# Attention stage: reordering of the software pipeline within a period on the Scalar, Tensor and Vector engines

A Trainium2 kernel in raw Bass, reviewed for correctness before it was run.

## The reference

~~~python
import numpy as np
import jax
import jax.numpy as jnp
def _softmax(x, axis=-1):
    return jax.nn.softmax(x, axis=axis)
def _gelu(x):
    return jax.nn.gelu(x, approximate=True)
def _silu(x):
    return jax.nn.silu(x)
def _sigmoid(x):
    return jax.nn.sigmoid(x)
def _layernorm(x, axis=-1, eps=1e-05):
    m = jnp.mean(x, axis=axis, keepdims=True)
    v = jnp.var(x, axis=axis, keepdims=True)
    return (x - m) / jnp.sqrt(v + eps)
def _scatter_add(tgt, idx, src, axis=0):
    return tgt.at[idx].add(src)
def _segment_sum(src, seg, n):
    return jax.ops.segment_sum(src, seg, n)
kernel_name = 'mk_gnn_ffn_d2_gnn_r8_587a0b'
def setup_inputs(seed: int=0):
    np.random.seed(seed)
    _w = jnp.asarray
    def _rec_inputs():
        import jax
        import jax.numpy as jnp
        _gk = jax.random.key(seed)
        x = -0.0003713 + 1 * jax.random.normal(jax.random.fold_in(_gk, 1), (6250, 256), jnp.float32)
        src = jax.random.randint(jax.random.fold_in(_gk, 2), (200000,), 0, 6250, jnp.int32)
        dst = jax.random.randint(jax.random.fold_in(_gk, 3), (200000,), 0, 6250, jnp.int32)
        _o = jnp.argsort(dst, stable=True)
        src = src[_o]
        dst = dst[_o]
        edge_weight = -7.32377e-05 + 0.176746 * jax.random.normal(jax.random.fold_in(_gk, 13), (200000,), jnp.float32)
        return (x, src, dst, edge_weight)
    x, src, dst, edge_weight = _rec_inputs()
    def _L0_gnn_setup():
        import jax, jax.numpy as jnp
        import numpy as np
        N_NODES = 6250
        NNZ = 200000
        D_FEAT = 256
        key = jax.random.key(seed)
        k_x, k_v, k_r, k_c = jax.random.split(key, 4)
        x = jax.random.normal(k_x, (N_NODES, D_FEAT), dtype=jnp.float32)
        std = 1.0 / np.sqrt(NNZ / N_NODES)
        values = jax.random.normal(k_v, (NNZ,), dtype=jnp.float32) * std
        row = jax.random.randint(k_r, (NNZ,), 0, N_NODES, dtype=jnp.int64)
        col = jax.random.randint(k_c, (NNZ,), 0, N_NODES, dtype=jnp.int64)
        return {'x': x, 'values': values, 'row': row, 'col': col}
    _L0_gnn_all = _L0_gnn_setup()
    _L0_gnn_in = {k: v for k, v in _L0_gnn_all.items() if k in ()}
    del _L0_gnn_all
    def _L0_ffn_setup():
        import math
        import jax, jax.numpy as jnp
        import numpy as np
        CAPACITY_FACTOR = 1.25
        TOP_K = 2
        LN_EPS = 1e-05
        def _layer_norm(x, gamma, beta):
            mu = jnp.mean(x, axis=-1, keepdims=True)
            var = jnp.var(x, axis=-1, keepdims=True)
            return (x - mu) * jax.lax.rsqrt(var + LN_EPS) * gamma + beta
        key = jax.random.key(seed)
        ks = jax.random.split(key, 4)
        B, S, D, F, E = (8, 512, 256, 512, 8)
        x = jax.random.normal(ks[0], (B, S, D), dtype=jnp.float32)
        Wr = jax.random.normal(ks[1], (D, E), dtype=jnp.float32) / np.sqrt(D)
        br = jnp.zeros((E,), jnp.float32)
        W1 = jax.random.normal(ks[2], (E, D, F), dtype=jnp.float32) / np.sqrt(D)
        b1 = jnp.zeros((E, F), jnp.float32)
        W2 = jax.random.normal(ks[3], (E, F, D), dtype=jnp.float32) / np.sqrt(F)
        b2 = jnp.zeros((E, D), jnp.float32)
        gamma = jnp.ones((D,), jnp.float32)
        beta = jnp.zeros((D,), jnp.float32)
        return {'x': x, 'Wr': Wr, 'br': br, 'W1': W1, 'b1': b1, 'W2': W2, 'b2': b2, 'gamma': gamma, 'beta': beta}
    _L0_ffn_all = _L0_ffn_setup()
    _L0_ffn_in = {k: v for k, v in _L0_ffn_all.items() if k in ('Wr', 'br', 'W1', 'b1', 'W2', 'b2', 'gamma', 'beta')}
    del _L0_ffn_all
    def _L1_gnn_setup():
        import jax, jax.numpy as jnp
        import numpy as np
        N, IN_DIM, OUT_DIM, HEADS, E = (6250, 256, 256, 4, 100000)
        HEAD_DIM = OUT_DIM // HEADS
        NEG_SLOPE = 0.2
        key = jax.random.key(seed)
        k = jax.random.split(key, 6)
        h = jax.random.normal(k[0], (N, IN_DIM), dtype=jnp.float32)
        edge_index = jax.random.randint(k[1], (2, E), 0, N, dtype=jnp.int32)
        W = jax.random.normal(k[2], (OUT_DIM, IN_DIM), dtype=jnp.float32) * (1.0 / np.sqrt(IN_DIM))
        b = jnp.zeros((OUT_DIM,), dtype=jnp.float32)
        a_src = jax.random.normal(k[3], (HEADS, HEAD_DIM), dtype=jnp.float32) * (1.0 / np.sqrt(HEAD_DIM))
        a_dst = jax.random.normal(k[4], (HEADS, HEAD_DIM), dtype=jnp.float32) * (1.0 / np.sqrt(HEAD_DIM))
        return {'h': h, 'edge_index': edge_index, 'W': W, 'b': b, 'a_src': a_src, 'a_dst': a_dst}
    _L1_gnn_all = _L1_gnn_setup()
    _L1_gnn_in = {k: v for k, v in _L1_gnn_all.items() if k in ('W', 'b', 'a_src', 'a_dst')}
    del _L1_gnn_all
    def _L1_ffn_setup():
        import jax, jax.numpy as jnp
        import numpy as np
        B, T, D, H, L = (16, 512, 256, 256, 2)
        def _lstm(x, W_ih, W_hh, b_ih, b_hh):
            x_proj = jnp.einsum('btd,gd->btg', x, W_ih) + b_ih + b_hh
            h0 = jnp.zeros((x.shape[0], W_hh.shape[1]), x.dtype)
            c0 = jnp.zeros_like(h0)
            def step(carry, xp):
                h, c = carry
                gates = xp + h @ W_hh.T
                i, f, g, o = jnp.split(gates, 4, axis=-1)
                c = jax.nn.sigmoid(f) * c + jax.nn.sigmoid(i) * jnp.tanh(g)
                h = jax.nn.sigmoid(o) * jnp.tanh(c)
                return ((h, c), h)
            _, hs = jax.lax.scan(step, (h0, c0), jnp.swapaxes(x_proj, 0, 1))
            return jnp.swapaxes(hs, 0, 1)
        key = jax.random.key(seed)
        ks = jax.random.split(key, 9)
        s = 1.0 / np.sqrt(H)
        u = lambda k, shape: jax.random.uniform(k, shape, jnp.float32, -s, s)
        return {'x': jax.random.normal(ks[0], (B, T, D), jnp.float32), 'W_ih': u(ks[1], (4 * H, D)), 'W_hh': u(ks[2], (4 * H, H)), 'b_ih': u(ks[3], (4 * H,)), 'b_hh': u(ks[4], (4 * H,)), 'W_lin': u(ks[5], (L, H)), 'b_lin': u(ks[6], (L,)), 'fw_att': jnp.full((1, H), 0.001, jnp.float32), 'bw_att': jnp.full((1, H), 0.001, jnp.float32)}
    _L1_ffn_all = _L1_ffn_setup()
    _L1_ffn_in = {k: v for k, v in _L1_ffn_all.items() if k in ('W_ih', 'W_hh', 'b_ih', 'b_hh', 'W_lin', 'b_lin', 'fw_att', 'bw_att')}
    del _L1_ffn_all
    return {'x': x, 'src': src, 'dst': dst, 'edge_weight': edge_weight, 'L0_ffn_Wr': _L0_ffn_in['Wr'], 'L0_ffn_br': _L0_ffn_in['br'], 'L0_ffn_W1': _L0_ffn_in['W1'], 'L0_ffn_b1': _L0_ffn_in['b1'], 'L0_ffn_W2': _L0_ffn_in['W2'], 'L0_ffn_b2': _L0_ffn_in['b2'], 'L0_ffn_gamma': _L0_ffn_in['gamma'], 'L0_ffn_beta': _L0_ffn_in['beta'], 'L1_gnn_W': _L1_gnn_in['W'], 'L1_gnn_b': _L1_gnn_in['b'], 'L1_gnn_a_src': _L1_gnn_in['a_src'], 'L1_gnn_a_dst': _L1_gnn_in['a_dst'], 'L1_ffn_W_ih': _L1_ffn_in['W_ih'], 'L1_ffn_W_hh': _L1_ffn_in['W_hh'], 'L1_ffn_b_ih': _L1_ffn_in['b_ih'], 'L1_ffn_b_hh': _L1_ffn_in['b_hh'], 'L1_ffn_W_lin': _L1_ffn_in['W_lin'], 'L1_ffn_b_lin': _L1_ffn_in['b_lin'], 'L1_ffn_fw_att': _L1_ffn_in['fw_att'], 'L1_ffn_bw_att': _L1_ffn_in['bw_att']}
def reference(x, src, dst, edge_weight, L0_ffn_Wr, L0_ffn_br, L0_ffn_W1, L0_ffn_b1, L0_ffn_W2, L0_ffn_b2, L0_ffn_gamma, L0_ffn_beta, L1_gnn_W, L1_gnn_b, L1_gnn_a_src, L1_gnn_a_dst, L1_ffn_W_ih, L1_ffn_W_hh, L1_ffn_b_ih, L1_ffn_b_hh, L1_ffn_W_lin, L1_ffn_b_lin, L1_ffn_fw_att, L1_ffn_bw_att):
    import jax
    import jax.numpy as jnp
    def _L0_gnn_ref(x, values, row, col):
        import jax, jax.numpy as jnp
        import numpy as np
        N_NODES = 6250
        NNZ = 200000
        D_FEAT = 256
        msgs = values[:, None] * x[col]
        out = jax.ops.segment_sum(msgs, row, num_segments=N_NODES)
        return out
    def _L0_ffn_ref(x, Wr, br, W1, b1, W2, b2, gamma, beta):
        import math
        import jax, jax.numpy as jnp
        import numpy as np
        CAPACITY_FACTOR = 1.25
        TOP_K = 2
        LN_EPS = 1e-05
        def _layer_norm(x, gamma, beta):
            mu = jnp.mean(x, axis=-1, keepdims=True)
            var = jnp.var(x, axis=-1, keepdims=True)
            return (x - mu) * jax.lax.rsqrt(var + LN_EPS) * gamma + beta
        B, S, D = x.shape
        E = Wr.shape[1]
        N = B * S
        K = TOP_K
        logits = jnp.mean(x, axis=1) @ Wr + br
        routing_weights = jax.nn.softmax(logits, axis=-1)
        capacity = float(math.ceil(N * CAPACITY_FACTOR / E))
        expected_loads = routing_weights.sum(axis=0) * (N / B)
        scale = jnp.where(expected_loads > capacity, capacity / expected_loads, 1.0)
        routing_weights = jax.nn.softmax(routing_weights * scale, axis=-1)
        rw_tok = jnp.broadcast_to(routing_weights[:, None, :], (B, S, E)).reshape(N, E)
        top_w, top_i = jax.lax.top_k(rw_tok, K)
        top_w = jax.nn.softmax(top_w, axis=-1)
        xf = x.reshape(N, D)
        h = jax.nn.gelu(jnp.einsum('nd,edf->enf', xf, W1) + b1[:, None, :], approximate=False)
        y = jnp.einsum('enf,efd->end', h, W2) + b2[:, None, :]
        w_dense = jnp.zeros((N, E), x.dtype).at[jnp.arange(N)[:, None], top_i].add(top_w)
        out = jnp.einsum('ne,end->nd', w_dense, y).reshape(B, S, D)
        out = _layer_norm(out + x, gamma, beta)
        return out
    def _L1_gnn_ref(h, edge_index, W, b, a_src, a_dst):
        import jax, jax.numpy as jnp
        import numpy as np
        N, IN_DIM, OUT_DIM, HEADS, E = (6250, 256, 256, 4, 100000)
        HEAD_DIM = OUT_DIM // HEADS
        NEG_SLOPE = 0.2
        idx_i, idx_j = (edge_index[0], edge_index[1])
        Wh = (h @ W.T + b).reshape(N, HEADS, HEAD_DIM)
        alpha_src = jnp.einsum('nhd,hd->nh', Wh, a_src)
        alpha_dst = jnp.einsum('nhd,hd->nh', Wh, a_dst)
        e = jax.nn.leaky_relu(alpha_src[idx_i] + alpha_dst[idx_j], NEG_SLOPE)
        m = jax.ops.segment_max(e, idx_i, num_segments=N)
        ex = jnp.exp(e - m[idx_i])
        denom = jax.ops.segment_sum(ex, idx_i, num_segments=N)
        att = ex / denom[idx_i]
        out = jax.ops.segment_sum(att[:, :, None] * Wh[idx_j], idx_i, num_segments=N)
        return out.reshape(N, OUT_DIM)
    def _L1_ffn_ref(x, W_ih, W_hh, b_ih, b_hh, W_lin, b_lin, fw_att, bw_att):
        import jax, jax.numpy as jnp
        import numpy as np
        B, T, D, H, L = (16, 512, 256, 256, 2)
        def _lstm(x, W_ih, W_hh, b_ih, b_hh):
            x_proj = jnp.einsum('btd,gd->btg', x, W_ih) + b_ih + b_hh
            h0 = jnp.zeros((x.shape[0], W_hh.shape[1]), x.dtype)
            c0 = jnp.zeros_like(h0)
            def step(carry, xp):
                h, c = carry
                gates = xp + h @ W_hh.T
                i, f, g, o = jnp.split(gates, 4, axis=-1)
                c = jax.nn.sigmoid(f) * c + jax.nn.sigmoid(i) * jnp.tanh(g)
                h = jax.nn.sigmoid(o) * jnp.tanh(c)
                return ((h, c), h)
            _, hs = jax.lax.scan(step, (h0, c0), jnp.swapaxes(x_proj, 0, 1))
            return jnp.swapaxes(hs, 0, 1)
        lstm_out = _lstm(x, W_ih, W_hh, b_ih, b_hh)
        logits = jnp.einsum('bth,lh->btl', lstm_out, W_lin) + b_lin
        g = jax.lax.stop_gradient(jnp.argmax(logits, axis=-1).astype(lstm_out.dtype))[..., None]
        w = g * lstm_out
        inc = jnp.cumsum(w, axis=1)
        prefix = inc - w
        suffix = inc[:, -1:, :] - inc
        return 2.0 * lstm_out + prefix * fw_att + suffix * bw_att
    edge_index = jnp.stack([src, dst])
    x = x + _L0_gnn_ref(_layernorm(x, axis=-1), edge_weight, src, dst)
    x = x + _L0_ffn_ref(_layernorm(x, axis=-1)[None], L0_ffn_Wr, L0_ffn_br, L0_ffn_W1, L0_ffn_b1, L0_ffn_W2, L0_ffn_b2, L0_ffn_gamma, L0_ffn_beta)[0]
    x = x + _L1_gnn_ref(_layernorm(x, axis=-1), edge_index, L1_gnn_W, L1_gnn_b, L1_gnn_a_src, L1_gnn_a_dst)
    x = x + _L1_ffn_ref(_layernorm(x, axis=-1)[None], L1_ffn_W_ih, L1_ffn_W_hh, L1_ffn_b_ih, L1_ffn_b_hh, L1_ffn_W_lin, L1_ffn_b_lin, L1_ffn_fw_att, L1_ffn_bw_att)[0]
    return x
_drawn_inputs = setup_inputs
def setup_inputs(seed=0):
    import zlib
    import numpy as np
    out = dict(_drawn_inputs(seed))
    spreads = {'L0_ffn_br': (0.0, 0.1),
     'L0_ffn_b1': (0.0, 0.42),
     'L0_ffn_b2': (0.0, 0.269),
     'L0_ffn_gamma': (1.0, 0.2),
     'L0_ffn_beta': (0.0, 0.1),
     'L1_gnn_b': (0.0, 0.1),
     'L1_ffn_fw_att': (0.0010000000474974513, 0.6),
     'L1_ffn_bw_att': (0.0010000000474974513, 0.6)}
    factors = {'L0_ffn_Wr': 64.0,
     'L1_ffn_b_ih': 3.063,
     'L1_ffn_b_hh': 2.837,
     'L1_ffn_W_lin': 5.968,
     'L1_gnn_a_src': 2.669,
     'L1_ffn_b_lin': 3.526}
    for name, (base, spread) in spreads.items():
        noise = np.random.default_rng([zlib.crc32(name.encode()), seed]).standard_normal(out[name].shape)
        drawn = base * np.exp(spread * noise) if base else spread * noise
        out[name] = jnp.asarray(drawn.astype(out[name].dtype))
    for name, factor in factors.items():
        out[name] = (out[name] * factor).astype(out[name].dtype)
    return out
~~~

## The kernel before

This version passed the check below.

Parts that the change does not touch are left out, as marked.

~~~python
from contextlib import ExitStack
import concourse.bass as bass
from concourse import mybir
F32 = mybir.dt.float32
BF16 = mybir.dt.bfloat16
I32 = mybir.dt.int32
ALU = mybir.AluOpType
ACT = mybir.ActivationFunctionType
AX = mybir.AxisListType
ds = bass.ds
P = 128
N = 6250
D = 256
E = 200000
NB = -(-N // P)
NP = NB * P
TAIL = N - (NB - 1) * P
GB = 7
NG = NB // GB
GN = GB * P
HEADS = 4
HD = D // HEADS
EP = P
EF = E // P
ER = E - EF * P
EC = EF + 1
U = 16
HU = U // 2
GU = 4
GPT = U // GU
UP = U // 2
NI = -(-((E - NB) // (2 * P) + NB) // UP) * U
TURNS = NI // U
RF = 3
SU = 20
WAYS = 5
BIG = float(2 ** 100)
PARTS3 = 3
RW = D + HEADS + HEADS * PARTS3 // 2
RING = 4
HALVES = NI // HU
BODIES = HALVES // RING
HP = HU // 2
EPS = 1e-5
NEXP, FF = 8, 512
FC = FF // P
CAP = float(-(-N * 5 // (4 * NEXP)))
LU = 5
def own_wait(eng, g):
    eng.sem_inc(g["waits_carried"][eng.engine.name], 1)
def pair_blocks(nc, g, engine, i, k0, n):
    return nc.values_load_multi_w_load_instructions(
        g["BI"][0:1, ds(i * UP + k0, n)], [engine], min_val=0, max_val=NB,
        skip_runtime_bounds_check_because="a number of blocks counted on the chip, at most NB")[1]
def layer_norm_group(dve, nc, g, rows, out, t, base, i):
    step, mv, root, rstd, tmp = t["step"], t["mv"], t["root"], t["rstd"], t["tmp"]
# ... lines 57 to 83 left out
LN_STEPS = 3 * GB + 6
LN_VE = 2 * GB + 1
# ... lines 86 to 115 left out
def stage_scatter(nc, sb, sem, g):
    SH = SU // 2
    per = SU // WAYS
    FULL = EC // SU
    REST = EC - FULL * SU
    PARTS = g["parts"]
    ITS, PARTS = PARTS, len(PARTS)
    START = [sum(ITS[:c]) for c in range(PARTS)]
    W = max(ITS) * SU
    ROOT_AT = 5
    DB = 18
# ... lines 127 to 407 left out
def stage_aggregate(nc, sb, sem, g):
# ... lines 409 to 414 left out
    with nc.Block() as block:
# ... lines 416 to 440 left out
        def _(dve):
            def picks(i, h):
                dve.wait_ge(summed, i * UP + (h + 1) * (UP // 2))
                for u in range(h * HU, (h + 1) * HU):
# ... lines 445 to 448 left out
            def adds(i, h):
                blocks = pair_blocks(nc, g, mybir.EngineType.DVE, i, h * UP // 2, UP // 2)
                for n, b in enumerate(blocks):
                    k = h * UP // 2 + n
                    dve.wait_ge(summed, i * UP + (UP + k + 1))
                    dve.wait_ge(added, i * UP + (UP + k))
                    nc.vector.tensor_tensor(g["X"][:, ds(b, 1), :], g["X"][:, ds(b, 1), :], sums[k], ALU.add).then_inc(added, 1)
            nc.vector.memset(free[:, 1:2], 0.0).then_inc(added, UP)
            picks(0, 0)
            with dve.Fori(0, TURNS) as i:
                picks(i, 1)
                adds(i, 0)
                picks(i + 1, 0)
                adds(i, 1)
def stage_experts(nc, sb, sem, g):
# ... lines 464 to 651 left out
def stage_heads(nc, sb, sem, g):
    W = D + 2 * HEADS
# ... lines 654 to 658 left out
    V = D + HEADS
    g["rows"] = nc.dram_tensor("row_table", (NP, RW), F32, kind="Internal").ap()
# ... lines 661 to 666 left out
    AHEAD = 4
    STEPS = 3 * GB + 5
    with nc.Block() as block:
# ... lines 670 to 696 left out
        def _(pe):
# ... lines 698 to 708 left out
            for i in range(NG):
                pe.wait_ge(copied, 4 * (i + 1))
                for u in range(GB):
# ... lines 712 to 716 left out
                    m.then_inc(whole, 1)
                    if u == AHEAD and i + 1 < NG:
                        turn(i + 1)
        @block.scalar
# ... lines 721 to 784 left out
                normalise(i + 1, lambda k: evacuate(i, range(0, 3)))
                evacuate(i, range(3, GB))
            evacuate(NG - 1, range(GB))
def stage_maxima(nc, sb, sem, g):
    pool_ = g["ADE"][:, :, :].rearrange("p n h -> p (n h)")
    a = RING * HU * P
    b = a + HU * HEADS * (HD + 1)
    g["pick"] = pool_[:, 0:a].rearrange("p (r u s) -> p r u s", r=RING, u=HU)
    g["msg0"] = pool_[:, a:b].rearrange("p (u h d) -> p u h d", u=HU, h=HEADS)
    g["ident4"] = pool_[:, b:b + HEADS * P // 2].bitcast(BF16).rearrange("p (h e) -> p h e", h=HEADS)
    g["pen"] = g["EW"][:, 0:HU * P].bitcast(BF16).rearrange("p (r u s) -> p r u s", r=2, u=HU)
    g["FL"] = g["BW"][:, 0:HALVES * (HP + 1)].rearrange("p (h k) -> p h k", k=HP + 1)
    changed = sb("mx_changed", [P, NI // 2])
    step = sem("mx_step")
    with nc.Block() as block:
        @block.vector
        def _(dve):
            n = [0]
            def link(ins):
                n[0] += 1
                ins.then_inc(step, 1)
                dve.wait_ge(step, n[0])
            pairs = g["BW"][:, 0:NI:2]
            link(nc.vector.memset(changed[:, 0:1], 0.0))
            link(nc.vector.tensor_tensor(changed[:, 1:NI // 2], pairs[:, 1:NI // 2], pairs[:, 0:NI // 2 - 1], ALU.not_equal))
            link(nc.vector.tensor_scalar(g["FL"][:, :, 1:HP + 1], changed[:, :].rearrange("p (h k) -> p h k", k=HP), -BIG, None, ALU.mult))
            link(nc.vector.memset(g["FL"][:, :, 0:1], -BIG))
            for k in range(HEADS):
                link(nc.vector.tensor_copy(g["ident4"][:, k, :], g["ident"][:, :]))
def stage_attend(nc, sb, sem, g):
    W = D + HEADS
    MV = 2
    K3 = HU * PARTS3 * HEADS
    idx = sb("at_idx", [P, RING, HU], I32)
    rows = sb("at_rows", [P, RING, HU, RW])
    pick, pen, ident4 = g["pick"], g["pen"], g["ident4"]
    pick_t = sb("at_pick_t", [P, HU, P])
    alpha = sb("at_alpha", [P, 2, HU, PARTS3 * HEADS], BF16)
    alpha_t = sb("at_alpha_t", [K3, 2, P], BF16)
    spread = sb("at_spread", [K3, HU * HEADS], BF16)
    reset = sb("at_reset", [P, 2, HEADS, HP + 1])
    best = sb("at_best", [P, 2, HEADS, HP + 1])
    most = sb("at_most", [P, 2, HEADS, HP + 1])
    sums_m = sb("at_sums_m", [P, 2, HEADS, HP])
    node = sb("at_node", [P, 2, 3, HEADS, HP])
    drop = sb("at_drop", [P, 2, HEADS, HP])
    fade = sb("at_fade", [P, 2, HEADS, HP])
    z = sb("at_z", [P, 2, HU, HEADS])
    msg = [g["msg0"], sb("at_msg", [P, HU, HEADS, HD + 1])[:, :, :, :]]
    free = sb("at_free", [1, 2])
    staged, picked, penned, gathered, adt_out, adt, maxed, reduced, carried, placed_as, stepped, faded = (sem("at_" + n) for n in (
        "staged", "picked", "penned", "gathered", "adt_out", "adt", "maxed", "reduced", "carried", "placed_as", "stepped", "faded"))
    turned, tcopied, ea_done, soft, exped, messaged, messaged_act, summed, scaled, added, consts = (sem("at_" + n) for n in (
        "turned", "tcopied", "ea_done", "soft", "exped", "messaged", "messaged_act", "summed", "scaled", "added", "consts"))
    ps = g["ps"]
    tp, side = ps[4], ps[5]
    ea = [side[:, h * HU * 2 * HEADS:(h + 1) * HU * 2 * HEADS] for h in range(2)]
    alpha_ps = side[0:K3, 256:256 + P]
    sums = [ps[6], ps[7]]
    got0 = 16 * GU * TURNS
    NODE = 6
    FREE_BANKS = 2
    def at(i, r, per, k):
        return i * (RING * per) + (r * per + k)
    def there(i, r):
        return not isinstance(i, int) or 0 <= i * RING + r < HALVES
    def landed(eng, i, r):
        eng.wait_ge(g["got"][r % RING], i * (16 * HU) + (r // RING) * (16 * HU) + (got0 + 16 * HU))
    def blocks_of(engine, i, r):
        return nc.values_load_multi_w_load_instructions(
            g["BI"][0:1, ds(i * (RING * HP) + r * HP, HP)], [engine], min_val=0, max_val=NB,
            skip_runtime_bounds_check_because="a number of blocks counted on the chip, at most NB")[1]
    with nc.Block() as block:
        @block.gpsimd
        def _(pool):
            def gather(i, r):
                pool.wait_ge(staged, at(i, r, 1, 1))
                if not isinstance(i, int):
                    pool.wait_ge(messaged, at(i, r, 1, 1 - RING))
                    pool.wait_ge(messaged_act, at(i, r, 1, 1 - RING))
                own_wait(pool, g)
                for u in range(HU):
                    pool.indirect_dma_start(rows[:, r, u, :], None, g["rows"],
                                            bass.IndirectOffsetOnAxis(ap=idx[:, r, u:u + 1], axis=0)).then_inc(g["got"][r], 16)
            for r in range(RING):
                gather(0, r)
            with pool.Fori(1, BODIES) as i:
                for r in range(RING):
                    gather(i, r)
        @block.scalar
        def _(act):
            def stage_index(i, r):
                nc.scalar.copy(idx[:, r % RING, :], g["DST"][:, ds(i * (RING * HU) + r * HU, HU)]).then_inc(staged, 1)
            def gather_alpha(i, r):
                landed(act, i, r)
                nc.scalar.copy(alpha[:, r % 2, :, :], rows[:, r % RING, :, D + HEADS:RW].bitcast(BF16)).then_inc(gathered, 1)
            def copy_alpha(i, r):
                act.wait_ge(adt_out, at(i, r, 1, 1))
                nc.scalar.copy(alpha_t[:, r % 2, :], alpha_ps).then_inc(adt, 1)
            def carry(i, r):
                act.wait_ge(stepped, at(i, r, NODE, 1))
                nc.scalar.copy(best[:, (r + 1) % 2, :, 0], most[:, r % 2, :, HP]).then_inc(carried, 1)
            def fading(i, r):
                act.wait_ge(stepped, at(i, r, NODE, NODE))
                if there(i, r - 2):
                    act.wait_ge(scaled, at(i, r - 2, HP, HP))
                nc.scalar.activation(fade[:, r % 2, :, :], drop[:, r % 2, :, :], ACT.Exp).then_inc(faded, 1)
            def alpha_src(i, r):
                blocks = blocks_of(mybir.EngineType.Activation, i, r)
                nc.scalar.copy(reset[:, r % 2, :, :], g["FL"][:, ds(i * RING + r, 1), :].to_broadcast([P, HEADS, HP + 1]))
                for k in range(HP):
                    m = nc.scalar.copy(node[:, r % 2, 0, :, k], g["AS"][:, ds(blocks[k], 1), 0:HEADS].rearrange("p a h -> p (a h)"))
                m.then_inc(placed_as, 1)
            def exponentials(i, r):
                act.wait_ge(soft, at(i, r, 4, 4))
                if there(i, r - 2):
                    act.wait_ge(summed, at(i, r - 2, HP, HP))
                nc.scalar.activation(msg[r % 2][:, :, :, HD], z[:, r % 2, :, :], ACT.Exp).then_inc(exped, 1)
            def messages(i, r):
                landed(act, i, r)
                act.wait_ge(exped, at(i, r, 1, 1))
                for u in range(MV, HU):
                    for k in range(HEADS):
                        m = nc.scalar.activation(msg[r % 2][:, u, k, 0:HD], rows[:, r % RING, u, k * HD:(k + 1) * HD], ACT.Copy,
                                                 scale=msg[r % 2][:, u, k, HD:HD + 1])
                m.then_inc(messaged_act, 1)
            def penalties(i, r):
                for q in range(2):
                    act.wait_ge(picked, at(i, r, 2, q + 1))
                    nc.scalar.activation(pen[:, r % 2, 4 * q:4 * q + 4, :].rearrange("p u s -> p (u s)"),
                                         pick[:, r % RING, 4 * q:4 * q + 4, :].rearrange("p u s -> p (u s)"),
                                         ACT.Copy, scale=BIG, bias=-BIG).then_inc(penned, 1)
            def copy_turned(i, r):
                for q in range(2):
                    act.wait_ge(turned, at(i, r, 2, q + 1))
                    nc.scalar.activation(pick_t[:, 4 * q:4 * q + 4, :].rearrange("p u e -> p (u e)"), tp[:, :], ACT.Copy,
                                         scale=1.0 / BIG, bias=1.0).then_inc(tcopied, 1)
            def period(i, r):
                if there(i, r - 1):
                    gather_alpha(i, r - 1)
                    copy_alpha(i, r - 1)
                if there(i, r - 2):
                    carry(i, r - 2)
                    fading(i, r - 2)
                if there(i, r - 1):
                    alpha_src(i, r - 1)
                if there(i, r - 2):
                    exponentials(i, r - 2)
                    messages(i, r - 2)
                if there(i, r + 2):
                    stage_index(i, r + 2)
                if there(i, r):
                    penalties(i, r)
                if there(i, r - 1):
                    copy_turned(i, r - 1)
            act.wait_ge(consts, 1)
            for r in range(2):
                stage_index(0, r)
            for r in range(RING):
                period(0, r)
            with act.Fori(1, BODIES - 1) as i:
                for r in range(RING):
                    period(i, r)
            for r in range(RING):
                period(BODIES - 1, r)
            for r in range(3):
                period(BODIES, r)
        @block.tensor
        def _(pe):
            def turn_alpha(i, r):
                pe.wait_ge(gathered, at(i, r, 1, 1))
                if there(i, r - 1):
                    pe.wait_ge(adt, at(i, r - 1, 1, 1))
                nc.tensor.matmul(alpha_ps, alpha[:, r % 2, :, :].rearrange("p u k -> p (u k)"), ident4[:, 0, :], start=True, stop=True).then_inc(adt_out, 1)
            def masked(i, r, k):
                pe.wait_ge(penned, at(i, r, 2, k // 2 + 1))
                pe.wait_ge(adt, at(i, r, 1, 1))
                pe.wait_ge(reduced, at(i, r, HP, k - 1) + FREE_BANKS)
                for u in (2 * k, 2 * k + 1):
                    bank = ps[2 * (k % 2) + u % 2]
                    nc.tensor.matmul(bank[:, :], pen[:, r % 2, u, :], ident4.rearrange("p h e -> p (h e)"), start=True, stop=False)
                    for h in range(HEADS):
                        c = u * HEADS + h
                        m = nc.tensor.matmul(bank[:, h * P:(h + 1) * P], spread[:, c:c + 1].to_broadcast([K3, P]), alpha_t[:, r % 2, :],
                                             start=False, stop=h == HEADS - 1)
                m.then_inc(maxed, 1)
            def turns(i, r):
                for q in range(2):
                    if q > 0 or there(i, r - 1):
                        pe.wait_ge(tcopied, at(i, r, 2, q))
                    pe.wait_ge(penned, at(i, r, 2, q + 1))
                    for n in range(4):
                        m = nc.tensor.matmul(tp[:, n * P:(n + 1) * P], pen[:, r % 2, 4 * q + n, :], ident4[:, 0, :], start=True, stop=True)
                    m.then_inc(turned, 1)
            def scores(i, r):
                pe.wait_ge(tcopied, at(i, r, 2, 2))
                pe.wait_ge(stepped, at(i, r, NODE, 4))
                for u in range(HU):
                    m = nc.tensor.matmul(ea[r % 2][:, u * 2 * HEADS:(u + 1) * 2 * HEADS], pick_t[:, u, :],
                                         node[:, r % 2, 0:2, :, u // 2], start=True, stop=True)
                m.then_inc(ea_done, 1)
            def collect(i, r, k):
                if k == 0:
                    pe.wait_ge(messaged, at(i, r, 1, 1))
                    pe.wait_ge(messaged_act, at(i, r, 1, 1))
                pe.wait_ge(added, at(i, r, HP, k - 1) + FREE_BANKS)
                for u in (2 * k, 2 * k + 1):
                    m = nc.tensor.matmul(sums[k % 2][:, 0:W], pick[:, r % RING, u, :], msg[r % 2][:, u, :, :].rearrange("p h d -> p (h d)"),
                                         start=u == 2 * k, stop=u == 2 * k + 1)
                m.then_inc(summed, 1)
            def period(i, r):
                if there(i, r - 1):
                    turn_alpha(i, r - 1)
                for k in range(HP):
                    if there(i, r - 3):
                        collect(i, r - 3, k)
                    if there(i, r - 1):
                        masked(i, r - 1, k)
                    if k == 0 and there(i, r - 2):
                        scores(i, r - 2)
                if there(i, r - 1):
                    turns(i, r - 1)
            pe.wait_ge(consts, 1)
            for r in range(RING):
                period(0, r)
            with pe.Fori(1, BODIES) as i:
                for r in range(RING):
                    period(i, r)
            for r in range(3):
                period(BODIES, r)
        @block.vector
        def _(dve):
            vec = nc.vector
            def picks(i, r, q):
                for u in range(4 * q, 4 * q + 4):
                    m = vec.tensor_scalar(pick[:, r % RING, u, :], g["iota"][:, :], g["LO"][:, ds(i * (RING * HU) + r * HU + u, 1)], None, ALU.is_equal)
                m.then_inc(picked, 1)
            def reduce(i, r, k):
                dve.wait_ge(maxed, at(i, r, HP, k + 1))
                bank = 2 * (k % 2)
                vec.tensor_reduce(best[:, r % 2, :, k + 1], g["banks"][:, bank:bank + 2, :].rearrange("p u (h e) -> p h u e", h=HEADS), AX.XY, ALU.max).then_inc(reduced, 1)
            def nodes(i, r):
                now, alpha, shift = most[:, r % 2, :, :], node[:, r % 2, 0, :, :], node[:, r % 2, 1:3, :, :]
                dve.wait_ge(reduced, at(i, r, HP, HP) + FREE_BANKS)
                dve.wait_ge(carried, at(i, r, 1, 1))
                dve.wait_ge(placed_as, at(i, r, 1, 1))
                flat = lambda t: t[:, r % 2, :, :].rearrange("p h k -> p (h k)")
                vec.tensor_tensor_scan(flat(most), flat(reset), flat(best), -BIG, ALU.add, ALU.max).then_inc(stepped, 1)
                dve.wait_ge(stepped, at(i, r, NODE, 1))
                vec.tensor_tensor(sums_m[:, 0, :, :], alpha, now[:, :, 1:HP + 1], ALU.add).then_inc(stepped, 1)
                vec.tensor_tensor(sums_m[:, 1, :, :], alpha, now[:, :, 0:HP], ALU.add).then_inc(stepped, 1)
                dve.wait_ge(stepped, at(i, r, NODE, 3))
                vec.scalar_tensor_tensor(out=shift, in0=sums_m[:, :, :, :], scalar=0.2, in1=sums_m[:, :, :, :], op0=ALU.mult, op1=ALU.max).then_inc(stepped, 1)
                dve.wait_ge(stepped, at(i, r, NODE, 4))
                vec.tensor_tensor(drop[:, r % 2, :, :], node[:, r % 2, 2, :, :], node[:, r % 2, 1, :, :], ALU.subtract).then_inc(stepped, 1)
                dve.wait_ge(stepped, at(i, r, NODE, 5))
                vec.tensor_scalar(drop[:, r % 2, :, :], drop[:, r % 2, :, :], 0.0, None, ALU.min).then_inc(stepped, 1)
            def softmax(i, r):
                e = ea[r % 2].rearrange("p (u k) -> p u k", u=HU)
                zz = z[:, r % 2, :, :]
                landed(dve, i, r)
                dve.wait_ge(ea_done, at(i, r, 1, 1))
                vec.tensor_tensor(zz, e[:, :, 0:HEADS], rows[:, r % RING, :, D:D + HEADS], ALU.add).then_inc(soft, 1)
                dve.wait_ge(soft, at(i, r, 4, 1))
                vec.scalar_tensor_tensor(out=zz, in0=zz, scalar=0.2, in1=zz, op0=ALU.mult, op1=ALU.max).then_inc(soft, 1)
                dve.wait_ge(soft, at(i, r, 4, 2))
                vec.tensor_tensor(zz, zz, e[:, :, HEADS:2 * HEADS], ALU.subtract).then_inc(soft, 1)
                dve.wait_ge(soft, at(i, r, 4, 3))
                vec.tensor_scalar(zz, zz, 0.0, None, ALU.min).then_inc(soft, 1)
            def messages(i, r):
                dve.wait_ge(exped, at(i, r, 1, 1))
                m = msg[r % 2][:, 0:MV, :, :].rearrange("p u h d -> p (u h) d")
                x = rows[:, r % RING, 0:MV, 0:D].rearrange("p u (h d) -> p u h d", h=HEADS)
                vec.tensor_tensor(msg[r % 2][:, 0:MV, :, 0:HD], x, msg[r % 2][:, 0:MV, :, HD:HD + 1].to_broadcast([P, MV, HEADS, HD]), ALU.mult).then_inc(messaged, 1)
            def fold(i, r, k, blocks):
                acc = g["NUM"][:, ds(blocks[k], 1), :].rearrange("p a n -> p (a n)")
                heads = g["NUM"][:, ds(blocks[k], 1), :].rearrange("p a (h d) -> p (a h) d", h=HEADS)
                if k == 0:
                    dve.wait_ge(faded, at(i, r, 1, 1))
                dve.wait_ge(added, at(i, r, HP, k) + FREE_BANKS)
                vec.tensor_tensor(heads, heads, fade[:, r % 2, :, k:k + 1].to_broadcast([P, HEADS, HD + 1]), ALU.mult).then_inc(scaled, 1)
                dve.wait_ge(scaled, at(i, r, HP, k + 1))
                dve.wait_ge(summed, at(i, r, HP, k + 1))
                vec.tensor_tensor(acc, acc, sums[k % 2][:, 0:W], ALU.add).then_inc(added, 1)
            def period(i, r):
                old, mid, new = there(i, r - 3), there(i, r - 2), there(i, r - 1)
                if mid:
                    nodes(i, r - 2)
                if old:
                    blocks = blocks_of(mybir.EngineType.DVE, i, r - 3)
                    fold(i, r - 3, 0, blocks)
                if there(i, r):
                    picks(i, r, 0)
                if mid:
                    softmax(i, r - 2)
                if new:
                    reduce(i, r - 1, 0)
                if old:
                    fold(i, r - 3, 1, blocks)
                if new:
                    reduce(i, r - 1, 1)
                if mid:
                    messages(i, r - 2)
                if old:
                    fold(i, r - 3, 2, blocks)
                if new:
                    reduce(i, r - 1, 2)
                if there(i, r):
                    picks(i, r, 1)
                if old:
                    fold(i, r - 3, 3, blocks)
                if new:
                    reduce(i, r - 1, 3)
            vec.memset(best[:, :, :, :], -BIG).then_inc(carried, 1)
            vec.tensor_reduce(spread[:, :].rearrange("k (u h) -> k u h", u=HU), g["ident"][0:K3, 0:K3].rearrange("k (u p h) -> k u h p", u=HU, p=PARTS3),
                              AX.X, ALU.max).then_inc(consts, 1)
            vec.memset(free[:, 0:1], 0.0).then_inc(reduced, FREE_BANKS)
            dve.wait_ge(carried, 1)
            period(0, 0)
            vec.memset(g["NUM"][:, :, :], 0.0).then_inc(added, FREE_BANKS)
            for r in range(1, RING):
                period(0, r)
            with dve.Fori(1, BODIES) as i:
                for r in range(RING):
                    period(i, r)
            for r in range(3):
                period(BODIES, r)
def stage_project(nc, sb, sem, g):
    xn, xt = sb("xp_xn", [P, GB, D]), sb("xp_xt", [P, 2, 2, GN])
    w = sb("xp_w", [P, 2, 4 * D])
    b_ih = sb("xp_bih", [P, 4 * D])
    out = sb("xp_out", [P, GB, 4 * D])
    den = sb("xp_den", [P, NB, HEADS])
    stats, mv = sb("xp_stats", [P, GB, 6]), sb("xp_mv", [P, GB, 2])
    ve, root, rstd, tmp = (sb("xp_" + k, [P, GB]) for k in ("ve", "root", "rstd", "tmp"))
    b_hh = out[:, 0, :]
    loaded, scaled, step, normed, rooted, turned, copied, whole, evac = (sem("xp_" + n) for n in (
        "loaded", "scaled", "step", "normed", "rooted", "turned", "copied", "whole", "evac"))
    stored = [sem(f"xp_stored{u}") for u in range(GB)]
    ps = g["ps"]
    Q = 2 * GB
    AHEAD = 9
    STEP0, STEPS = 4, 7 * GB + 5
    with nc.Block() as block:
        @block.sync
        def _(sp):
            sp.dma_start(w[:, :, :], g["L1_ffn_W_ihT"].rearrange("(c p) n -> p c n", p=P)).then_inc(loaded, 16)
            sp.dma_start(b_ih[:, :], g["L1_ffn_b_ihP"].to_broadcast([P, 4 * D])).then_inc(loaded, 16)
            sp.dma_start(b_hh, g["L1_ffn_b_hhP"].to_broadcast([P, 4 * D])).then_inc(loaded, 16)
            for i in range(NG):
                for u in range(GB):
                    sp.wait_ge(evac, i * Q + 2 * (u + 1))
                    sp.dma_start(g["xp"][(i * GB + u) * P:(i * GB + u + 1) * P, :], out[:, u, :]).then_inc(stored[u], 16)
            for u in range(GB):
                sp.wait_ge(stored[u], 16 * NG)
        @block.tensor
        def _(pe):
            def turn(i):
                pe.wait_ge(normed, i + 1)
                pe.wait_ge(copied, 4 * i)
                for c in range(2):
                    for u in range(GB):
                        m = nc.tensor.transpose(ps[2 * c + u // 4][:, (u % 4) * P:(u % 4 + 1) * P], xn[:, u, c * P:(c + 1) * P], g["ident"][:, :])
                        if u in (3, GB - 1):
                            m.then_inc(turned, 1)
            pe.wait_ge(scaled, 6)
            turn(0)
            for i in range(NG):
                pe.wait_ge(copied, 4 * (i + 1))
                for q in range(Q):
                    u, n = q // 2, q % 2
                    if i * Q + q >= 4:
                        pe.wait_ge(evac, i * Q + q - 3)
                    for c in range(2):
                        m = nc.tensor.matmul(ps[4 + (i * Q + q) % 4][:, :], xt[:, i % 2, c, u * P:(u + 1) * P], w[:, c, n * 512:(n + 1) * 512], start=c == 0, stop=c == 1)
                    m.then_inc(whole, 1)
                    if q == AHEAD and i + 1 < NG:
                        turn(i + 1)
        @block.scalar
        def _(act):
            for i in range(NG):
                act.wait_ge(step, STEP0 + i * STEPS + 6 * GB + 1)
                nc.scalar.sqrt(root[:, :], ve[:, :]).then_inc(rooted, 1)
                if i >= 2:
                    act.wait_ge(whole, (i - 1) * Q)
                for c in range(2):
                    for h, (a, n) in enumerate(((0, 4), (4, GB - 4))):
                        act.wait_ge(turned, 4 * i + 2 * c + h + 1)
                        nc.scalar.copy(xt[:, i % 2, c, a * P:(a + n) * P], ps[2 * c + h][:, 0:n * P]).then_inc(copied, 1)
        @block.vector
        def _(dve):
            vec = nc.vector
            n = [0]
            def done(ins):
                n[0] += 1
                ins.then_inc(step, 1)
            def link(ins):
                done(ins)
                dve.wait_ge(step, n[0])
            dve.wait_ge(loaded, 16 * 3)
            link(vec.tensor_tensor(b_ih[:, :], b_ih[:, :], b_hh, ALU.add))
            for row in (w[:, 0, :], w[:, 1, :], b_ih[:, :]):
                for a, b in ((0, HD), (3 * HD, 4 * HD)):
                    v = row.rearrange("p (j k) -> p j k", j=4)[:, :, a:b]
                    vec.tensor_scalar(v, v, 0.5, None, ALU.mult).then_inc(scaled, 1)
            dve.wait_ge(scaled, 6)
            dn = g["NUM"][:, 0:NB, HD:D + HEADS:HD + 1]
            link(vec.tensor_scalar(den[:, :, :], dn, 0.0, None, ALU.is_equal))
            link(vec.tensor_tensor(den[:, :, :], den[:, :, :], dn, ALU.add))
            link(vec.reciprocal(den[:, :, :], den[:, :, :]))
            assert n[0] == STEP0
            def evacuate(i, qs):
                for q in qs:
                    dve.wait_ge(whole, i * Q + q + 1)
                    if i > 0 and q % 2 == 0:
                        dve.wait_ge(stored[q // 2], 16 * i)
                    vec.tensor_tensor(out[:, q // 2, (q % 2) * 512:(q % 2 + 1) * 512], ps[4 + (i * Q + q) % 4][:, :],
                                      b_ih[:, (q % 2) * 512:(q % 2 + 1) * 512], ALU.add).then_inc(evac, 1)
            def normalise(i, between):
                for u in range(GB):
                    b = i * GB + u
                    for h in range(HEADS):
                        x = g["X"][:, b, h * HD:(h + 1) * HD]
                        done(vec.scalar_tensor_tensor(out=x, in0=g["NUM"][:, b, h * (HD + 1):h * (HD + 1) + HD], scalar=den[:, b, h:h + 1], in1=x,
                                                      op0=ALU.mult, op1=ALU.add))
                between(0)
                dve.wait_ge(step, n[0])
                for u in range(GB):
                    done(vec.bn_stats(stats[:, u, :], g["X"][:, i * GB + u, :]))
                dve.wait_ge(step, n[0])
                for u in range(GB):
                    done(vec.bn_aggr(mv[:, u, :], stats[:, u, :]))
                dve.wait_ge(step, n[0])
                done(vec.tensor_scalar(ve[:, :], mv[:, :, 1], EPS, None, ALU.add))
                between(1)
                dve.wait_ge(rooted, i + 1)
                link(vec.reciprocal(rstd[:, :], root[:, :]))
                link(vec.tensor_tensor(tmp[:, :], ve[:, :], rstd[:, :], ALU.mult))
                link(vec.tensor_tensor(tmp[:, :], tmp[:, :], rstd[:, :], ALU.mult))
                link(vec.tensor_scalar(tmp[:, :], tmp[:, :], -0.5, 1.5, ALU.mult, ALU.add))
                link(vec.tensor_tensor(rstd[:, :], rstd[:, :], tmp[:, :], ALU.mult))
                between(2)
                if i > 0:
                    dve.wait_ge(turned, 4 * i)
                for u in range(GB):
                    m = vec.tensor_scalar(xn[:, u, :], g["X"][:, i * GB + u, :], mv[:, u, 0:1], rstd[:, u:u + 1], ALU.subtract, ALU.mult)
                    if u < GB - 1:
                        done(m)
                m.then_inc(normed, 1)
            normalise(0, lambda k: None)
            assert n[0] == STEP0 + STEPS
            for i in range(NG - 1):
                normalise(i + 1, lambda k: evacuate(i, range(2 * k, 2 * k + 2)))
                evacuate(i, range(6, Q))
            evacuate(NG - 1, range(Q))
def stage_lstm(nc, sb, sem, g):
    R = 8
    PER = LU
    TILES = (3, 2)
# ... lines 1244 to 1248 left out
    SC = 3
    d0, d1 = sb("ls_d0", [P, 2 * SC]), sb("ls_d1", [P, 2 * SC])
    cell = sb("ls_cell", [P, 2 * SC])
    PAD = 1
# ... lines 1253 to 1260 left out
    ROUNDS = N // PER
# ... lines 1262 to 1470 left out
_INS = ["x", "src", "dst", "edge_weight", "L0_ffn_Wr", "L0_ffn_br", "L0_ffn_W1", "L0_ffn_b1T", "L0_ffn_W2", "L0_ffn_b2",
# ... lines 1472 to 1500 left out
def build(nc, ins, out):
    with ExitStack() as ctx:
        g = dict(ins)
        sem = lambda name: ctx.enter_context(nc.semaphore(name))
        keep = lambda name, shape, dt=F32: ctx.enter_context(nc.sbuf_tensor(name, shape, dt))
        g["banks"] = ctx.enter_context(nc.psum_tensor("banks", [P, 8, 512], F32))
        g["ps"] = [g["banks"][:, k, :] for k in range(8)]
        g["y"] = nc.dram_tensor("y_table", (NP, D), F32, kind="Internal").ap()
        g["rec"] = [nc.dram_tensor(f"rec_table{k}", (P * NI, RF), F32, kind="Internal").ap() for k in range(WAYS)]
        g["wh"] = nc.dram_tensor("wh_table", (NP, D + HEADS), F32, kind="Internal").ap()
        g["ad"] = nc.dram_tensor("alpha_dst_table", (NP, HEADS), F32, kind="Internal").ap()
        g["xp"] = nc.dram_tensor("projections", (NP, 4 * D), F32, kind="Internal").ap()
# ... lines 1513 to 1520 left out
        def stage(f):
            with ExitStack() as own:
                f(nc, lambda name, shape, dt=F32: own.enter_context(nc.sbuf_tensor(name, shape, dt)), sem, g)
        stage(stage_normalise)
        with ExitStack() as items:
            kept = lambda name, shape, dt=F32: items.enter_context(nc.sbuf_tensor(name, shape, dt))
            g["BW"] = kept("item_block", [P, NI])
            g["BI"] = kept("pair_block", [1, NI // 2 + UP], I32)
            with ExitStack() as recs:
                g["REC"] = recs.enter_context(nc.sbuf_tensor("records", [EP, EC, RF], F32))
                g["POS"] = recs.enter_context(nc.sbuf_tensor("places", [EP, EC], I32))
# ... lines 1532 to 1542 left out
            with ExitStack() as scores:
                g["ADE"] = scores.enter_context(nc.sbuf_tensor("item_alpha_dst", [P, NI + U, HEADS], F32))
# ... lines 1545 to 1550 left out
def kernel(**inputs):
# ... lines 1552 to 1555 left out
    aps = {k: nc.dram_tensor("in_" + k, a.shape, mybir.dt.from_np(a.dtype), kind="ExternalInput").ap() for k, a in arrays.items()}
    out = nc.dram_tensor("out", (N, D), F32, kind="ExternalOutput").ap()
# ... lines 1558 to 1561 left out
~~~

## The change

The change rebalances one pipeline period of `stage_attend` without touching the arithmetic. The Vector engine builds both halves of the one-hot picks first and runs `nodes` for the newest half at the period's end, one period earlier than before. The Scalar engine turns picks into penalties before the exponentials. The Tensor engine issues the first `collect` and the `scores` ahead of the masked-maximum matmuls, so that softmax can start sooner and the remaining folds interleave with the reductions.

~~~diff
--- before.py
+++ after.py
@@ -927,15 +927,15 @@
                     carry(i, r - 2)
                     fading(i, r - 2)
                 if there(i, r - 1):
                     alpha_src(i, r - 1)
+                if there(i, r):
+                    penalties(i, r)
                 if there(i, r - 2):
                     exponentials(i, r - 2)
                     messages(i, r - 2)
                 if there(i, r + 2):
                     stage_index(i, r + 2)
-                if there(i, r):
-                    penalties(i, r)
                 if there(i, r - 1):
                     copy_turned(i, r - 1)
             act.wait_ge(consts, 1)
             for r in range(2):
@@ -992,18 +992,21 @@
                     m = nc.tensor.matmul(sums[k % 2][:, 0:W], pick[:, r % RING, u, :], msg[r % 2][:, u, :, :].rearrange("p h d -> p (h d)"),
                                          start=u == 2 * k, stop=u == 2 * k + 1)
                 m.then_inc(summed, 1)
             def period(i, r):
-                if there(i, r - 1):
+                old, mid, new = there(i, r - 3), there(i, r - 2), there(i, r - 1)
+                if new:
                     turn_alpha(i, r - 1)
+                if old:
+                    collect(i, r - 3, 0)
+                if mid:
+                    scores(i, r - 2)
                 for k in range(HP):
-                    if there(i, r - 3):
-                        collect(i, r - 3, k)
-                    if there(i, r - 1):
+                    if new:
                         masked(i, r - 1, k)
-                    if k == 0 and there(i, r - 2):
-                        scores(i, r - 2)
-                if there(i, r - 1):
+                    if old and k < HP - 1:
+                        collect(i, r - 3, k + 1)
+                if new:
                     turns(i, r - 1)
             pe.wait_ge(consts, 1)
             for r in range(RING):
                 period(0, r)
@@ -1067,35 +1070,25 @@
                 dve.wait_ge(summed, at(i, r, HP, k + 1))
                 vec.tensor_tensor(acc, acc, sums[k % 2][:, 0:W], ALU.add).then_inc(added, 1)
             def period(i, r):
                 old, mid, new = there(i, r - 3), there(i, r - 2), there(i, r - 1)
-                if mid:
-                    nodes(i, r - 2)
+                if there(i, r):
+                    picks(i, r, 0)
+                    picks(i, r, 1)
                 if old:
                     blocks = blocks_of(mybir.EngineType.DVE, i, r - 3)
                     fold(i, r - 3, 0, blocks)
-                if there(i, r):
-                    picks(i, r, 0)
                 if mid:
                     softmax(i, r - 2)
+                for k in range(HP):
+                    if new:
+                        reduce(i, r - 1, k)
+                    if mid and k == 0:
+                        messages(i, r - 2)
+                    if old and k < HP - 1:
+                        fold(i, r - 3, k + 1, blocks)
                 if new:
-                    reduce(i, r - 1, 0)
-                if old:
-                    fold(i, r - 3, 1, blocks)
-                if new:
-                    reduce(i, r - 1, 1)
-                if mid:
-                    messages(i, r - 2)
-                if old:
-                    fold(i, r - 3, 2, blocks)
-                if new:
-                    reduce(i, r - 1, 2)
-                if there(i, r):
-                    picks(i, r, 1)
-                if old:
-                    fold(i, r - 3, 3, blocks)
-                if new:
-                    reduce(i, r - 1, 3)
+                    nodes(i, r - 1)
             vec.memset(best[:, :, :, :], -BIG).then_inc(carried, 1)
             vec.tensor_reduce(spread[:, :].rearrange("k (u h) -> k u h", u=HU), g["ident"][0:K3, 0:K3].rearrange("k (u p h) -> k u h p", u=HU, p=PARTS3),
                               AX.X, ALU.max).then_inc(consts, 1)
             vec.memset(free[:, 0:1], 0.0).then_inc(reduced, FREE_BANKS)
~~~

## The check

The check is the build for the chip, then a run in the instruction-level simulator with its race detector on. The run must end, and the outputs must be finite and agree with the reference within bounds. The ways it can end:

A. it passes
B. a data race: two accesses to the same memory (SBUF, PSUM or DRAM) that nothing orders, a PSUM bank conflict among them
C. a semaphore race: a wait that different increments can meet, or an increment or clear that is not ordered with a wait and can change what the wait sees
D. deadlock or hang: instructions wait on each other for ever, whether the build finds the cycle, the simulator stops, or the run times out
E. NaN or inf turns up in an output or on the way
F. wrong values: finite, but they differ from the reference by more than the check allows
G. a read of memory that was never written or still holds another tile's data, or an access out of bounds
H. the build refuses the kernel: no space, an operand or instruction that the hardware rules do not allow, or a check of the builder such as low-precision accumulation
I. the chip stops the program with an error

## The review, before the run

Notation: j is the half number, `i * RING + r`. A period j handles halves j to j-3.

**`pick` ring (4 slots).** `picks(j)` now opens the DVE period with no wait of its own. Slot j%4 was last read by `collect(j-4, 3)`. DVE `fold(j-4, 3)` in period j-1 waits `summed >= HP*(j-4)+4`, so the slot is free. `penalties(j-4)` precedes that through `penned` and PE order. Safe.

**`pen` (2 slots).** `penalties(j)` no longer follows `exponentials(j-2)`. Its slot was read by `masked(j-2)` and `turns(j-2)`. ACT `copy_turned(j-2)` in period j-1 already waited `turned >= 2*(j-2)+2`. Safe.

**`nodes(j-1)` at the end of DVE period j.**
- It needs `carried >= j`: one from the memset, then `carry(0)` to `carry(j-2)`, the last in ACT period j. It needs `placed_as >= j`, from `alpha_src(j-1)` in ACT period j. Both are reachable.
- `drop` was read by `fading(j-3)`; `fold(j-3, 0)` earlier in this period waits on `faded`.
- `node[...,1:3]` was read by `scores(j-3)`; `softmax(j-3)` waited on `ea_done`.
- `most` is freed by `carry(j-3)`. `best` column 0 and columns 1..HP are disjoint writes, as before.

**Deadlock.** PE runs collect0, scores, masked0, collect1, masked1, and so on to turns. DVE runs fold0, softmax, reduce0, messages, fold1, reduce1, and so on to nodes. `masked(j-1, k)` needs the reduce two places back, and `collect(j-3, k)` needs the fold two places back. Both come earlier in DVE order. `scores(j-2)` needs `stepped >= 6*(j-2)+4`, now produced in DVE period j-1. No cycle, and the drain periods balance.

**`idx`, `rows`, `msg`, `pick_t`, `fade`, `z`.** `stage_index(j+2)` still follows `messages(j-2)` and its `landed` wait. `copy_turned(j-1)` waits for `turns(j-1)`, which follows `scores(j-2)` on PE. The `summed`, `scaled` and `exped` guards are unchanged. Safe.

**PSUM banks 0–4, 6, 7.** Each is guarded as a whole by `reduced`, `tcopied` or `added`. Safe.

**PSUM bank 5 (`side`): least trust.** It holds both `ea` slots (columns 0–127, all 128 partitions) and `alpha_ps` (columns 256–383, partitions 0–95, since K3 = 8·3·4). PE writes both regions, ACT reads `alpha_ps`, and DVE reads `ea`. The Trainium skill's PSUM page says two engines on one bank and 32-partition quadrant collide even at disjoint columns. The two regions share three quadrants.

Before, the bank was one serial chain:
- `turn_alpha(j-1)`, then `copy_alpha(j-1)`;
- `masked(j-1, 0)` with `pe.wait_ge(adt, at(i, r, 1, 1))`, then `scores(j-2)`, `softmax(j-2)` and `exponentials(j-2)`;
- `gather_alpha(j)`, then `turn_alpha(j)`.

The wait on `adt` inside `masked` was the only thing holding `scores` behind ACT's read.

Now `scores(j-2)` precedes every `masked`. What PE has waited for by then:
- `gathered >= j`, which comes before `copy_alpha(j-1)` on ACT;
- `adt >= j-1`, the previous half's copy;
- for `collect(j-3, 0)`: `messaged`, `messaged_act` and `added`, all from period j-1;
- `tcopied >= 2*(j-2)+2` and `stepped >= 6*(j-2)+4`, both from period j-1.

None implies `adt >= j`. So the `scores(j-2)` writes to `ea` are unordered with ACT's `nc.scalar.copy(alpha_t[:, r % 2, :], alpha_ps)`. The first `ea` read in `softmax(j-2)` is unordered with that copy too.

At j = 2 there is no `collect` between them. `turn_alpha(1)` raises `adt_out`, ACT starts `copy_alpha(1)`, and PE goes straight to the eight matmuls of `scores(0)`. `tcopied >= 2` was met before `gather_alpha(1)` ran, and `stepped >= 4` very probably was. The accesses should overlap in time as well as lack an order.

**Numerics, shapes, initialisation.** The arithmetic and operand shapes are unchanged, and no new uninitialised read appears.

Chances: A 9, B 84, C 1, D 2, E 0, F 2, G 1, H 0, I 1.
Forecast: B.

## The result

The version failed with a data race.

~~~text
PsumBankConflict: PSUM bank conflict (core 0): Activation READ(banks) and the earlier PE WRITE(banks) both use PSUM bank 5, partitions 0-31, and nothing orders them: the earlier instruction is PE instruction #2688 and engine Activation is only synchronized with PE instructions through #2680. Two engines may not access one 2048-byte PSUM bank within the same 32-partition quadrant at the same time, reads included and whether or not their bytes overlap (here partitions 0-127 on PE and 0-95 on Activation): the bank is one single-ported RAM per partition and the hardware does not arbitrate. On trn2 the NEFF runs to completion and NRT reports TRAINIUM_NC_ERROR_TYPE_PSUM_COLLISION (NRT_EXEC_COMPLETED_WITH_ERR, code 1004), a colliding read can return corrupted data and a colliding Activation or DVE write is mostly dropped; measured for every pairing of a PE write, an Activation read or write and a DVE read or write in one block, clean across quadrants and across banks. Order the two with a semaphore wait, or put them on different banks. (neuron-cc's scheduler fences such pairs, in a pass concourse does not run; Tile serializes the accesses to each PSUM bank.)
Prior Instruction I-5556 :  PE Matmult out=[dt.float32@banks_set+2616:[[4096, 128], [1, 8]]] in=[dt.float32@at_node_set+3:[[96, 128], [4, 8]], dt.float32@at_pick_t_set+896:[[1024, 128], [1, 128]]] start_tensor_calc=True stop_tensor_calc=True tile_size=(128, 128) tile_position=(0, 0)  update:S[at_ea_done]++1
Current Instruction I-4384 : ACT TensorCopy wait:S[at_adt_out]>=2 out=[dt.bfloat16@at_alpha_t_set+128:[[256, 96], [1, 128]]] in=[dt.float32@banks_set+2816:[[4096, 96], [1, 128]]]  update:S[at_adt]++1
~~~

## The repair

A later version passed the same check. Against the failing version:

~~~diff
--- before.py
+++ after.py
@@ -833,19 +833,19 @@
     msg = [g["msg0"], sb("at_msg", [P, HU, HEADS, HD + 1])[:, :, :, :]]
     free = sb("at_free", [1, 2])
     staged, picked, penned, gathered, adt_out, adt, maxed, reduced, carried, placed_as, stepped, faded = (sem("at_" + n) for n in (
         "staged", "picked", "penned", "gathered", "adt_out", "adt", "maxed", "reduced", "carried", "placed_as", "stepped", "faded"))
     turned, tcopied, ea_done, soft, exped, messaged, messaged_act, summed, scaled, added, consts = (sem("at_" + n) for n in (
         "turned", "tcopied", "ea_done", "soft", "exped", "messaged", "messaged_act", "summed", "scaled", "added", "consts"))
     ps = g["ps"]
     tp, side = ps[4], ps[5]
     ea = [side[:, h * HU * 2 * HEADS:(h + 1) * HU * 2 * HEADS] for h in range(2)]
-    alpha_ps = side[0:K3, 256:256 + P]
+    alpha_ps = tp[0:K3, 0:P]
     sums = [ps[6], ps[7]]
     got0 = 16 * GU * TURNS
     NODE = 6
     FREE_BANKS = 2
     def at(i, r, per, k):
         return i * (RING * per) + (r * per + k)
     def there(i, r):
         return not isinstance(i, int) or 0 <= i * RING + r < HALVES
     def landed(eng, i, r):
@@ -948,19 +948,19 @@
             for r in range(RING):
                 period(BODIES - 1, r)
             for r in range(3):
                 period(BODIES, r)
         @block.tensor
         def _(pe):
             def turn_alpha(i, r):
                 pe.wait_ge(gathered, at(i, r, 1, 1))
                 if there(i, r - 1):
-                    pe.wait_ge(adt, at(i, r - 1, 1, 1))
+                    pe.wait_ge(tcopied, at(i, r - 1, 2, 2))
                 nc.tensor.matmul(alpha_ps, alpha[:, r % 2, :, :].rearrange("p u k -> p (u k)"), ident4[:, 0, :], start=True, stop=True).then_inc(adt_out, 1)
             def masked(i, r, k):
                 pe.wait_ge(penned, at(i, r, 2, k // 2 + 1))
                 pe.wait_ge(adt, at(i, r, 1, 1))
                 pe.wait_ge(reduced, at(i, r, HP, k - 1) + FREE_BANKS)
                 for u in (2 * k, 2 * k + 1):
                     bank = ps[2 * (k % 2) + u % 2]
                     nc.tensor.matmul(bank[:, :], pen[:, r % 2, u, :], ident4.rearrange("p h e -> p (h e)"), start=True, stop=False)
                     for h in range(HEADS):
~~~

## Which parts matter

Each of these was run through the same check:

- only the part of the repair at lines 842 to 842 (from `alpha_ps = side[0:K3, 256:256 + P]`) of the failing version: passed the check
- only the part of the repair at lines 957 to 957 (from `pe.wait_ge(adt, at(i, r - 1, 1, 1))`) of the failing version: failed with a data race, as before

## Why

**The shared bank.** `side`, which is `ps[5]`, holds two things in the failing version. The `ea` slots are `side[:, h * HU * 2 * HEADS:(h + 1) * HU * 2 * HEADS]`, which is columns 0–127 on all partitions. `alpha_ps = side[0:K3, 256:256 + P]` is columns 256–383 on partitions 0–95. No bytes overlap, but bank and quadrants do.

**What ordered them before.** In PE period j the old order was `turn_alpha(j-1)`, `collect(j-3, 0)`, `masked(j-1, 0)`, `scores(j-2)`. The line `pe.wait_ge(adt, at(i, r, 1, 1))` in `masked` made PE wait for ACT's `copy_alpha(j-1)`. So `scores` wrote bank 5 only after ACT had read `alpha_ps`.

**What the change did.** `scores(i, r - 2)` now stands before the loop that calls `masked`. Its own waits are `tcopied` at 2(j-2)+2 and `stepped` at 6(j-2)+4. `turn_alpha(j-1)` waits for `gathered >= j`, raised before `copy_alpha(j-1)` on ACT, and for `adt >= j-1`, the copy one half earlier. Nothing requires `adt >= j`.

**The tool's instructions.**
- The ACT copy waits for `at_adt_out` >= 2. `at(0, 1, 1, 1)` is 2, so it is `copy_alpha` of half 1.
- It reads offset 2816 = 5·512 + 256, the start of `alpha_ps`.
- The PE matmul writes offset 2616 = 5·512 + 56, which is `ea[0]` at u = 7. It reads `pick_t` at 896 = 7·128 and raises `at_ea_done`. It is the last matmul of a `scores` call for an even half; beside `copy_alpha(1)` in period 2 that is `scores(0)`.
- ACT is synchronized through #2680 and the conflict is with #2688. The gap of eight fits `turn_alpha(1)` followed by the eight matmuls of `scores(0)`.

**The repair.** `alpha_ps = tp[0:K3, 0:P]` moves the transposed alphas to bank 4. The run of this line alone passed, so it is the cure.
- Bank 5 is then used by PE and DVE only. `scores(j-2)` waits for `stepped`, raised by `nodes(j-2)` at the end of DVE period j-1, after `softmax(j-3)`.
- Bank 4 is used by PE and ACT only. `turns(j-1)` follows `masked(j-1)`, which waits for `adt`, so it cannot overwrite or collide with the copy.
- `turn_alpha(j)` waits for `gathered >= j+1`. On ACT `gather_alpha(j)` comes after `copy_turned(j-1)`, the last read of that bank.

This is a real ordering. It also removes a second unordered pair of the failing version, DVE's read of `ea` in `softmax(j-2)` against the same ACT copy. The tool's message does not name that pair.

**The other line.** Replacing the `adt` wait in `turn_alpha` by `pe.wait_ge(tcopied, at(i, r - 1, 2, 2))` failed alone, as before. It adds nothing for `scores`, which already waits for that value. With the bank moved it states directly an order that `gathered` implies. The `adt` wait it drops is implied by `gathered` too.

**Not settled.** A wait for `adt` of half j-1 inside `scores` should also order the pair, at the cost of holding PE; it would have to be left out where half j-1 does not exist, since the last `scores` call would otherwise wait for ever; not run. The message shows lack of order, not that the accesses overlapped in time.

## On a chip

Yes, whenever the two accesses overlap in time: the Trainium skill's page "PSUM — Partial Sum Buffer" reports that a TensorE write and a ScalarE read on one bank and quadrant raise `PSUM_COLLISION` even at disjoint columns, and that colliding reads mostly return wrong data. Here that could put wrong values in `alpha_t`, and the run would end with status 1004. Whether the timing on a chip makes them overlap is not shown.

## The review in hindsight

The forecast and the cause were both right. The deciding step was to treat bank 5 as one resource with three users, although `ea` and `alpha_ps` share no bytes. The next step was to ask which wait had ordered them before: "The wait on `adt` inside `masked` was the only thing holding `scores` behind ACT's read."

It then listed every value PE waits for in period j up to the new position of `scores` and found that none implies `adt >= j`. Its example of j = 2, `copy_alpha(1)` against `scores(0)`, is the pair the tool reported. It also named the `softmax` read against the same copy, which the tool's message does not name.

One claim went further than the evidence: "The accesses should overlap in time as well as lack an order." The message confirms only the missing order.

## What to carry to other kernels

When calls are moved along an engine's program, list the waits inside each call that used to come first. Later calls may have relied on them for buffers that the waiting call does not itself share. Check PSUM by bank and 32-partition quadrant rather than by bytes, and write down every engine that touches each bank. If two independent chains share a bank, look for a bank whose other accesses the existing waits already order with one of the chains: moving that chain there can remove the conflict without a new wait, as the run of the one-line part shows for this kernel.
